# A change to a kernel

A Trainium2 kernel in raw Bass for eight cores. Each change is traced through the code before it is run; then its result is given, and at the end why.

## The inputs

From the reference program:

~~~python
kernel_name = 'mk_seq_preln_d1_jaxref_1024_809a32'
def setup_inputs(seed: int = 0):
    np.random.seed(seed)
    _w = jnp.asarray
    def _L0_attn_setup():
        import jax, jax.numpy as jnp
        import numpy as np
        B, T, D, H = (2, 2048, 1024, 16)
        Dh = D // H
        def _rope(q, k):
            t = q.shape[2]
            dh = q.shape[3]
            inv_freq = 1.0 / 10000.0 ** (jnp.arange(0, dh, 2, dtype=jnp.float32) / dh)
            pos = jnp.arange(t, dtype=jnp.float32)
            freqs = pos[:, None] * inv_freq[None, :]
            sin = jnp.sin(freqs)[None, None]
            cos = jnp.cos(freqs)[None, None]
            def rot(x):
                xe, xo = (x[..., ::2], x[..., 1::2])
                re = xe * cos - xo * sin
                ro = xe * sin + xo * cos
                return jnp.stack([re, ro], axis=-1).reshape(x.shape)
            return (rot(q), rot(k))
        key = jax.random.key(seed)
        k1, k2, k3 = jax.random.split(key, 3)
        s = 1.0 / np.sqrt(D)
        return {'x': jax.random.normal(k1, (B, T, D), dtype=jnp.float32), 'w_qkv': jax.random.normal(k2, (3 * D, D), dtype=jnp.float32) * s, 'b_qkv': jnp.zeros((3 * D,), dtype=jnp.float32), 'w_out': jax.random.normal(k3, (D, D), dtype=jnp.float32) * s, 'b_out': jnp.zeros((D,), dtype=jnp.float32)}
    _L0_attn_in = _L0_attn_setup()
    def _L0_ffn_setup():
        import jax, jax.numpy as jnp
        import numpy as np
        OUT_FEATURES = 512
        IN_FEATURES = 512
        def _unfold_tt(G1, G2):
            W = jnp.einsum('abcd,cefg->abefdg', G1, G2)
            return W.reshape(OUT_FEATURES, IN_FEATURES)
        key = jax.random.key(seed)
        ks = jax.random.split(key, 5)
        std = np.sqrt(2.0 / IN_FEATURES).astype(np.float32)
        x = jax.random.normal(ks[0], (8, 4096, 2 * IN_FEATURES), dtype=jnp.float32)
        G1_R = jax.random.uniform(ks[1], (1, 32, 4, 32), jnp.float32, -std, std)
        G2_R = jax.random.uniform(ks[2], (4, 16, 1, 16), jnp.float32, -std, std)
        G1_I = jax.random.uniform(ks[3], (1, 32, 4, 32), jnp.float32, -std, std)
        G2_I = jax.random.uniform(ks[4], (4, 16, 1, 16), jnp.float32, -std, std)
        bias_real = jnp.zeros((OUT_FEATURES,), jnp.float32)
        bias_imag = jnp.zeros((OUT_FEATURES,), jnp.float32)
        return {'x': x, 'G1_R': G1_R, 'G2_R': G2_R, 'G1_I': G1_I, 'G2_I': G2_I, 'bias_real': bias_real, 'bias_imag': bias_imag}
    _L0_ffn_in = _L0_ffn_setup()
    _d = {
        "L0_attn_x": _L0_attn_in["x"],
        "L0_attn_w_qkv": _L0_attn_in["w_qkv"],
        "L0_attn_b_qkv": _L0_attn_in["b_qkv"],
        "L0_attn_w_out": _L0_attn_in["w_out"],
        "L0_attn_b_out": _L0_attn_in["b_out"],
        "L0_ffn_G1_R": _L0_ffn_in["G1_R"],
        "L0_ffn_G2_R": _L0_ffn_in["G2_R"],
        "L0_ffn_G1_I": _L0_ffn_in["G1_I"],
        "L0_ffn_G2_I": _L0_ffn_in["G2_I"],
        "L0_ffn_bias_real": _L0_ffn_in["bias_real"],
        "L0_ffn_bias_imag": _L0_ffn_in["bias_imag"],
    }
    _x0 = _d["L0_attn_x"]
    _d["L0_attn_x"] = jax.random.normal(jax.random.fold_in(jax.random.key(seed), 1), (16, 2048, 1024), dtype=_x0.dtype)
    del _x0
    return _d
~~~

## The kernel

This version passes the check below. Parts that the changes do not touch are left out, as marked.

~~~python
import numpy as np
import contextlib
import ml_dtypes
import concourse.bass as bass
import concourse.mybir as mybir
from concourse.bass_utils import run_bass_kernel_spmd
F32 = mybir.dt.float32
BF16 = mybir.dt.bfloat16
AF = mybir.ActivationFunctionType
ALU = mybir.AluOpType
AX = mybir.AxisListType
NCORES = 8
D = 1024
DH = 64
NFREQ = 32
SPW = 512
EPS = 1e-5
MASKED = 30000.0
LAG = 4
NP, NPT, NX, NO, NH, NST = 3, 5, 3, 3, 2, 6
KR = 6
def _qk_perm():
    perm = np.zeros(2 * D, dtype=np.int64)
    r = 0
    for base in (0, D):
        for jb in range(4):
            for eo in (0, 1):
                for hm in range(4):
                    for i in range(NFREQ):
                        perm[r] = base + 64 * (4 * jb + hm) + 2 * i + eo
                        r += 1
    return perm
def _theta_tables(T):
    inv_freq = 1.0 / 10000.0 ** (np.arange(0, DH, 2, dtype=np.float64) / DH)
    pos = np.arange(T, dtype=np.float64)
    th = pos[None, :] * inv_freq[:, None]
    out = []
    for shift in (0.0, np.pi / 2):
        red = np.mod(th + shift + np.pi, 2 * np.pi) - np.pi
        hi = np.clip(red.astype(np.float32), -3.1415925, 3.1415925)
        out.append(np.tile(hi, (4, 1)))
    return out
def _host_consts(T):
    c = {}
    c["ident"] = np.eye(128, dtype=np.float32).astype(ml_dtypes.bfloat16)
    c["posmask"] = (np.triu(np.ones((128, 128), np.float32), k=1) * MASKED
                    ).astype(ml_dtypes.bfloat16)
    th = _theta_tables(T)
    c["th"] = np.stack([t.reshape(128, T // SPW, SPW) for t in th], axis=2
                       ).transpose(1, 0, 2, 3).copy()
    return c
def _beats(NB, TT):
    out = []
    for b in range(NB):
        for g in range(4):
            for tt in range(TT):
                nh = 4 if tt < 4 else 2 if tt < 8 else 1
                for h0 in range(0, 4, nh):
                    out.append((b, g, tt, h0, nh))
    return out
def _slot_parts(beat, i):
    b, g, tt, h0, nh = beat
    nk = 128 * (tt + 1)
    if nh == 4:
        return [(2 * i, 0, nk, 0), (2 * i + 1, 0, nk, SPW)]
    if nh == 2:
        return [(h0 + i, 0, nk, 0)]
    return [(h0, 0, 1024, 0)] if i == 0 else [(h0, 1024, nk - 1024, 0)]
NPRE = NX + NPT
NFIRST = 16
def _x_turn(n):
    return n if n < NX else n - NPT if n >= NPRE else None
def _x_before(n):
    r = _x_turn(n)
    if r is None or r < NX:
        return None
    return r - NX if r < 2 * NX else n - NX
class Plan:
    def __init__(self, NB, TT):
        self.NB, self.TT = NB, TT
        self.beats = beats = _beats(NB, TT)
        self.N = N = len(beats)
        self.first, self.last = {}, {}
        for k, (b, g, tt, h0, nh) in enumerate(beats):
            self.first.setdefault((b, g, tt), k)
            self.last[b, g, tt] = k
        self.EXP, self.JM = [], []
        self.SLOT, self.PREV = [], []
        ne = nj = at = 0
        user = [-1] * 6
        for bt in beats:
            nj += bt[4] == 1
            self.JM.append(nj)
            for i in range(2):
# ... lines 95 to 99 left out
                self.SLOT.append(SPW * at)
                self.PREV.append(max(user[at:at + need]))
                user[at:at + need] = [len(self.SLOT) - 1] * need
                at += need
        self.place()
    def place(self):
        NB, TT, N, beats = self.NB, self.TT, self.N, self.beats
        jobs = []
        where = {}
        def job(key, nominal, deadline, cost, *needs):
            jobs.append((nominal, deadline, cost, key, needs))
        def start(s):
            return self.first[s // 4, s % 4, 0] if s < 4 * NB else N
        def span_jobs(s, sp, nq, nv, dq, dv):
            b, g = s // 4, s % 4
            x = [(("XT", b, t), 1.5) for t in range(4 * sp, 4 * sp + 4)]
            for m in "QK":
                u = 8 * s + 2 * sp + (m == "K")
# ... lines 118 to 128 left out
        for s in range(4 * NB):
            b, g = s // 4, s % 4
            s0, sn = start(s), start(s + 1)
            if s == 0:
                for t in range(4):
                    job(("XT", 0, t), -60, -50, 0.7)
                span_jobs(0, 0, -50, -50, -40, -40)
                for t in range(4, 8):
                    job(("XT", 0, t), -40, -30, 0.7)
                span_jobs(0, 1, -30, -2, -8, 2)
                for t in range(8, 12):
                    job(("XT", 0, t), -6, 2, 0.7)
            span_jobs(s, 2, s0, s0 + LAG + 2, s0 + 7, s0 + 13)
            if s == 0:
                for t in range(12, 16):
                    job(("XT", 0, t), 2, 10, 0.7)
                job(("BO", 0), 24, 40, 1.75)
                job(("BO", 1), 24, 40, 1.75)
# ... lines 147 to 150 left out
            if g == 3 and b + 1 < NB:
                for t in range(TT):
                    last = ("F", 8 * s + 2 * (t // 4) + 1, 1)
                    vlast = ("V", s, t // 4, 1)
                    nom = (s0 - 16, s0 - 10, s0 + 7, s0 + 15)[t // 4] + 1.5 * (t % 4)
                    job(("XT", b + 1, t), nom, nom + 8, 0.7,
                        (last, 0.5), (vlast, 0.5))
            if g == 3:
                for t in range(TT):
                    nom = self.last[b, 3, t] + LAG + 3
                    dl = self.first[b + 1, 0, t] + LAG - 1 if b + 1 < NB else N
                    for h in range(2):
                        job(("OP", b, t, h), nom, dl, 1.95,
                            *([(("OP", b, t, 0), 0)] if h else []))
                    job(("X2", b, t), nom + 2.5, dl + 4, 0.7, (("OP", b, t, 1), 3.0),
                        *([(("FF", b, t - 1, 1), 0.5)] if t else []))
                    for h in range(2):
                        job(("FF", b, t, h), nom + 3.5, dl + 6, 1.95, (("X2", b, t), 1.0),
                            *([(("FF", b, t, 0), 0)] if h else []))
        jobs.sort(key=lambda j: j[0])
        self.fills = []
        self.at = at = {}
        self.pos = pos = where
        self.xorder = []
        self.lorder = []
        free = []
        credit = 0.0
        left = list(jobs)
        def put(k, half, key):
            at.setdefault((k, half), []).append(len(self.fills))
            pos[key] = k + 0.5 * half
            self.fills.append(key)
        def eligible(key, needs, now):
            if any(n not in pos or pos[n] + lag > now for n, lag in needs):
                return False
            if key[0] in ("XT", "OP") and (key[0] == "XT" or key[3] == 0):
                n = len(self.xorder)
                old = _x_before(n)
                if old is not None and (free[old] is None or free[old] + 2.0 > now):
                    return False
            if key[0] in ("XT", "X2") and len(self.lorder) >= NH:
                return pos[self.lorder[-NH]] + 2.0 <= now and pos[self.lorder[-1]] + 0.5 <= now
            return True
        def placed(k, half, key):
            put(k, half, key)
            now = k + 0.5 * half
            if key[0] == "XT":
                self.xorder.append(key)
                free.append(now - 0.5)
            if key[0] == "OP" and key[3] == 0:
                self.xorder.append(key[:3])
                free.append(None)
            if key[0] == "FF" and key[3] == 1:
                free[self.xorder.index(("OP",) + key[1:3])] = now + 2.5
            if key[0] in ("XT", "X2"):
                self.lorder.append(key[:3])
        span = []
        for bt in beats:
            b, g, tt, h0, nh = bt
            cols = 128 * (tt + 1) * nh
            span.append(max(2.3, cols / 960 + 0.3 + 0.9, cols / 1200 + 0.19 * nh + 0.9))
        tick = [0.0]
        for k in range(N + 80):
            tick += [tick[-1] + (span[k] if k < N else 3.0) / 2] * 1
            tick += [tick[-1] + (span[k] if k < N else 3.0) / 2] * 1
        def pace(h):
# ... lines 217 to 219 left out
            rate = total = 0.0
            for d in sorted(todo):
                total += todo[d]
                d2 = int(2 * d)
                if d2 > h + 120:
                    break
                if d2 > h + 1:
                    rate = max(rate, total / (tick[d2] - tick[h]))
                else:
                    rate = 1.0
            return rate
        k = -64
        while left or k < N + LAG + 1:
            for half in range(2):
                now = k + 0.5 * half
                inside = 0 <= k < N
                if inside:
                    h = 2 * k + half
                    credit += 1.04 * pace(h) * (tick[h + 1] - tick[h])
                else:
                    credit += 1.6 if k < 0 else 2.0
                q = k - LAG
                if half == 0 and 0 <= q < N and (beats[q][4] != 1 or beats[q][3] % 2):
                    put(k, 0, ("PV", q))
                credit = min(credit, 2.0 if inside else 2.5)
                here = len(at.get((k, half), []))
                for turn in range(here, 2 if inside else 99):
                    ready = [j for j in left if j[0] <= now and eligible(j[3], j[4], now)]
                    late = sorted((j for j in ready if j[1] <= now), key=lambda j: j[1])
                    soon = sorted(ready, key=lambda j: (j[1], j[0]))
                    if inside and turn > here and not late:
                        break
                    found = late[0] if late else soon[0] if soon and credit > 0 else None
                    if found is None:
                        break
                    left.remove(found)
                    placed(k, half, found[3])
                    credit -= found[2]
            k += 1
            assert k < N + 200, left[:5]
        self.K0 = min(kk for kk, _ in at) - 6
        self.K1 = k + 8
        for b in range(1, NB):
            for t in range(TT):
                assert pos["OP", b - 1, t, 1] < self.first[b, 0, t] + LAG, (b, t)
        for s in range(4 * NB):
            for sp in range(4):
                k0 = self.first[s // 4, s % 4, 4 * sp]
                assert pos["F", 8 * s + 2 * sp + 1, 1] <= k0 - 4.5 or s + sp == 0, (s, sp)
                assert pos["V", s, sp, 1] < k0 + LAG, (s, sp)
        self.num = {key: j for j, key in enumerate(self.fills)}
        self.nth = {}
        count = {}
        kind = {"F": "qe", "V": "ve", "XT": "xt", "X2": "xt", "OP": "x2", "FF": "y",
                "PV": "n", "BO": "bo"}
        for key in self.fills:
            c = kind[key[0]]
            count[c] = count.get(c, 0) + 1
            self.nth[key] = count[c]
        self.pv_of = {}
        for key in self.fills:
            if key[0] == "PV":
                q = key[1]
                self.pv_of[q] = key
                if beats[q][4] == 1:
                    self.pv_of[q - 1] = key
        self.others()
    def others(self):
        self.dve, self.act, self.pool, self.sp = {}, {}, {}, {}
        pool, sp, st, rs, ln = [], [], [], [], []
        done = {}
        for (k, half), ns in sorted(self.at.items()):
            for j in ns:
                key = self.fills[j]
                p = k + 0.5 * half
                if key[0] in ("F", "V", "XT", "X2"):
                    self.act.setdefault((k, half), []).append(key)
                if key[0] == "PV" and self.beats[key[1]][4] == 1:
                    self.act.setdefault((k, half), []).append(key)
                if key[0] in ("OP", "FF", "PV", "BO"):
                    self.dve.setdefault((k, half), []).append(key)
                if key[0] == "XT":
                    n = self.xorder.index(key)
                    st.append((p - 3.5, ("ST",) + key[1:3]))
                    (pool if n >= NFIRST else sp).append((p - 6.5, ("LD", n)))
                if key[0] == "OP" and key[3] == 0:
                    n = self.xorder.index(key[:3])
                    pool.append((p - 2.5, ("LD", n)))
                if key[0] in ("XT", "X2"):
                    rs.append((p - 2.0, ("RS",) + key))
                    ln.append((p - 1.0, ("LN",) + key))
                    if key[0] == "XT":
                        done[self.xorder.index(key)] = p - 0.5
                if key[0] == "FF" and key[3] == 1:
                    pool.append((p + 1.3, ("OUT",) + key[1:3]))
                if key[0] == "F" and key[2] == 1:
                    pool.append((p + 1.0, ("ROPE", key[1])))
                if key[0] == "V" and key[2] == 3 and key[3] == 1 and key[1] + 1 < 4 * self.NB:
                    pool.append((max(p, self.pos["F", 8 * key[1] + 7, 1]) + 1.5,
                                 ("W", key[1] + 1)))
                if key[0] == "PV" and key[1] == self.last[self.beats[key[1]][:3]]:
                    sp.append((p + 1.4, ("ON", key[1])))
        for got, where in ((st, self.dve), (rs + ln, self.act)):
            for p, key in reversed(sorted(got, key=lambda e: e[0])):
                where.setdefault((int(np.floor(p)), int(2 * p) % 2), []).insert(0, key)
        for k in range(self.N):
            sp.append((k + 1.3, ("PT", k)))
        for c in range(8):
            pool.append((6 + 1.5 * c, ("WO", c)))
        pool.append((3, ("FFLD", 0)))
        for i in range(8):
            pool.append((28 + 6 * i, ("UN", i)))
        load = {}
        for p, key in pool + sp:
            if key[0] == "LD":
                load[key[1]] = p
        for p, key in pool:
            if key[0] == "OUT":
                done[self.xorder.index(("OP",) + key[1:])] = p + 1.2
        for n in range(len(self.xorder)):
            load[n] = max(load[n], done.get(_x_before(n), -999) + 0.01,
                          load.get(n - 1, -999) + 0.001)
        pool, sp = ([(load[key[1]] if key[0] == "LD" else p, key) for p, key in order]
                    for order in (pool, sp))
        pool.sort(key=lambda e: e[0])
        sp.sort(key=lambda e: e[0])
        self.pool_order = [key for _, key in pool]
        self.sp_order = [key for _, key in sp]
        lds = [key[1] for key in self.pool_order if key[0] == "LD"]
        assert lds == sorted(lds) and lds[0] == NFIRST
        assert all(key[0] == "XT" for key in self.xorder[:NFIRST])
        lns = [key[1:] for at in sorted(self.act) for key in self.act[at] if key[0] == "LN"]
        assert lns == self.lorder, [(a, b_) for a, b_ in zip(lns, self.lorder) if a != b_][:4]
        roots = [key[1:] for at in sorted(self.act) for key in self.act[at] if key[0] == "RS"]
        assert roots == self.lorder, [(a, b_) for a, b_ in zip(roots, self.lorder) if a != b_][:4]
def build_nc(NB, T):
    TT = T // 128
    NSP = T // SPW
    P = Plan(NB, TT)
    beats, N, EXP, JM = P.beats, P.N, P.EXP, P.JM
    fills, num, nth = P.fills, P.num, P.nth
    NSTEP = 4 * NB
    nc = bass.Bass("TRN2", target_bir_lowering=False,
                   dynamic_dma_scratch_size=16384)
    d_x = nc.dram_tensor("x", [NB, T, D], F32, kind="ExternalInput").ap()
    d_w = nc.dram_tensor("wg", [4, D, 768], F32, kind="ExternalInput").ap()
    d_bcols = nc.dram_tensor("bcols", [128, 16], F32, kind="ExternalInput").ap()
    d_bv = nc.dram_tensor("bvcol", [128, 8], F32, kind="ExternalInput").ap()
    d_woutT = nc.dram_tensor("woutT", [D, D], F32, kind="ExternalInput").ap()
    d_bout = nc.dram_tensor("bout", [1, D], F32, kind="ExternalInput").ap()
    d_gg = nc.dram_tensor("cores", [2, 128, 576], F32, kind="ExternalInput").ap()
    d_fb = nc.dram_tensor("fb", [1, 1024], F32, kind="ExternalInput").ap()
    d_c = {k: nc.dram_tensor(k, list(v.shape),
                             BF16 if v.dtype == ml_dtypes.bfloat16 else F32,
                             kind="ExternalInput").ap()
           for k, v in _host_consts(T).items()}
    d_y = nc.dram_tensor("y", [NB, T, D], F32, kind="ExternalOutput").ap()
    es = contextlib.ExitStack()
    def sem(name):
        return es.enter_context(nc.semaphore(name))
    def sb(name, shape, dt=F32):
        return es.enter_context(nc.sbuf_tensor(name, shape, dt))
    with es:
        ident = sb("identS", [128, 128], BF16)
        posmask = sb("maskS", [128, 128], BF16)
        sel = [sb(f"selS{i}", [128, 128], BF16) for i in range(2)]
        biasT = sb("biasT", [128, D], BF16)
        bcols = sb("bcolsS", [128, 16])
        bvcol = sb("bvcolS", [128, 8], BF16)
        mn = sb("mnS", [128, 32])
        fac = sb("facS", [128, 16])
        part = [sb(f"partS{i}", [128, 130]) for i in range(2)]
        rcp = sb("rcpS", [128, 16])
        eps = sb("epsS", [128, 1])
        lnst = [sb(f"lnS{i}", [128, 16]) for i in range(NST)]
        c4 = sb("c4", [128, T], BF16)
        s4 = sb("s4", [128, T], BF16)
        wo = sb("woS", [128, 8 * D], BF16)
        wt = [sb(f"wtS{i}", [128, 2048], BF16) for i in range(2)]
        xT = sb("xT", [128, 8 * T], BF16)
        oT = sb("oT", [128, 8 * T], BF16)
        qS = sb("qS", [128, 4 * 2 * SPW], BF16)
        kS = sb("kS", [128, KR * 2 * SPW], BF16)
        vS = sb("vS", [128, KR * 16 * 65], BF16)
        wS = sb("wS", [128, 8 * 768], BF16)
        pS = [sb(f"pS{i}", [128, T], BF16) for i in range(NP)]
        ptS = [sb(f"ptS{i}", [128, T], BF16) for i in range(NPT)]
        onS = [sb(f"onS{i}", [128, 256], BF16) for i in range(NO)]
        xr = [sb(f"xr{i}", [128, D]) for i in range(NX)]
        xh = [sb(f"xh{i}", [128, D], BF16) for i in range(NH)]
        def xbuf(n):
            r = _x_turn(n)
            return ptS[n - NX].ap().bitcast(F32) if r is None else xr[r % NX].ap()
        x2T = sb("x2T", [128, D + 512], BF16)
        eo_f = sb("eoF", [128, 2 * SPW])
        eo_t = sb("eoT", [128, 2 * SPW])
        stg = sb("stg", [128, 2 * SPW], BF16)
        oT32 = oT.ap().bitcast(F32)
        th = [oT32[:, 1024 * s:1024 * s + 1024] for s in range(NSP)]
        un_u = oT32[:, 6144:6656]
        un_v = oT32[:, 6656:6720]
        un_p = oT32[:, 6720:7232]
        un_a = oT32[:, 7232:7744]
        bo_f = oT32[0:1, 5120:6144]
        sc = es.enter_context(nc.psum_tensor("sc", [128, 3 * 1024], F32))
        gb = [es.enter_context(nc.psum_tensor(f"gb{i}", [128, SPW], F32)) for i in range(2)]
        s_c, s_b, s_w, s_wo, s_g, s_fl = map(sem, ("s_c", "s_b", "s_w", "s_wo", "s_g", "s_fl"))
        s_th = [sem(f"s_th{s}") for s in range(NSP)]
        s_xl = [sem(f"s_xl{i}") for i in range(NX)]
        s_xp = [sem(f"s_xp{i}") for i in range(NPT)]
        s_x = [sem(f"s_xf{i}") for i in range(NX)]
        s_set, s_trig, s_un, s_wt, s_bo = map(
            sem, ("s_set", "s_trig", "s_un", "s_wt", "s_bo"))
        s_s, s_fill = sem("s_s"), sem("s_fill")
        s_qe, s_ve, s_xt, s_n, s_x2, s_y = map(
            sem, ("s_qe", "s_ve", "s_xt", "s_n", "s_x2", "s_y"))
        s_min, s_m, s_exp, s_fac, s_part, s_sum, s_rc = map(
            sem, ("s_min", "s_m", "s_exp", "s_fac", "s_part", "s_sum", "s_rc"))
        s_pt = [sem(f"s_pt{i}") for i in range(NPT)]
        s_on = [sem(f"s_on{i}") for i in range(NO)]
        s_rm, s_rp, s_rs = map(sem, ("s_rm", "s_rp", "s_rs"))
        s_bn, s_st, s_ln, s_rstd, s_xh = map(sem, ("s_bn", "s_st", "s_ln", "s_rstd", "s_xh"))
        s_out = [sem(f"s_out{i}") for i in range(NX)]
        kinds = {"F": s_qe, "V": s_ve, "XT": s_xt, "X2": s_xt, "OP": s_x2, "FF": s_y,
                 "PV": s_n, "BO": s_bo}
        def released(j):
            return kinds[fills[j][0]], nth[fills[j]]
        def slot(sl):
            return P.SLOT[sl]
        def x_loaded(n):
            r = _x_turn(n)
            if r is None:
                return s_xp[n - NX], 16
            if n < NFIRST:
                return s_x[r % NX], 16 * (r // NX + 1)
            return s_xl[r % NX], 16 * (r // NX - (NFIRST - NPT - 1 - r % NX) // NX)
        def x_load(e, n):
            kind, b, tt = P.xorder[n]
            old = _x_before(n)
            if old is not None:
                okind, ob, ott = P.xorder[old]
                if okind == "XT":
                    e.wait_ge(s_xh, P.lorder.index((okind, ob, ott)) + 1)
                else:
                    e.wait_ge(s_out[_x_turn(old) % NX], store_of[old])
            e.dma_start(out=xbuf(n), in_=d_x[b, 128 * tt:128 * tt + 128, :]
                        ).then_inc(x_loaded(n)[0], 16)
        out_count = {}
        store_of = {}
        for key in P.pool_order:
            if key[0] == "OUT":
                n = P.xorder.index(("OP",) + key[1:])
                r = _x_turn(n) % NX
                out_count[r] = out_count.get(r, 0) + 1
                store_of[n] = 16 * out_count[r]
        def rows(b, g, tt):
            return TT * (4 * b + g) + tt
        def on_landed(e, q):
            for r in range(NO):
                n = len([i for i in range(q + 1) if i % NO == r])
                if n > 0:
                    e.wait_ge(s_on[r], 16 * n)
# ... lines 482 to 488 left out
        def last_fill(s, sp):
            return max([num["F", 8 * s + 2 * sp + 1, 1], num["V", s, sp, 1]])
        block = es.enter_context(nc.Block())
        @block.sync
        def _(e):
# ... lines 494 to 505 left out
            for key in P.sp_order:
# ... lines 507 to 509 left out
                elif key[0] == "PT":
# ... lines 511 to 515 left out
                    e.wait_ge(s_exp, EXP[2 * k + 1])
                    if k >= NPT:
                        e.wait_ge(s_fill, num[P.pv_of[k - NPT]] + 1)
                    e.dma_start_transpose(
                        out=ptS[k % NPT].ap()[:, 0:w].rearrange("p (c q) -> p c q", q=128),
                        in_=pS[k % NP].ap()[:, 0:w]).then_inc(s_pt[k % NPT], 16)
                else:
                    b, g, tt, h0, nh = beats[key[1]]
# ... lines 524 to 533 left out
                    e.dma_start_transpose(
                        out=oT3[:, 2 * g:2 * g + 2, 128 * tt:128 * tt + 128],
                        in_=onS[q % NO].ap()).then_inc(s_on[q % NO], 16)
        @block.tensor
        def _(e):
# ... lines 539 to 566 left out
            def project(j, bank, u, eo):
                s, sp, m = u // 8, u // 2 % 4, u % 2
                if eo == 0:
                    if m == 0 and sp == 0:
                        e.wait_ge(s_w, 128 * (s + 1))
                    e.wait_ge(s_xt, nth["XT", s // 4, 4 * sp + 3])
                c0 = 256 * m + 128 * eo
                for c in range(8):
                    mm = e.matmul(bank[0:128, 0:SPW], w3[:, c, c0:c0 + 128],
                                  xT3[:, c, SPW * sp:SPW * sp + SPW],
                                  start=(c == 0), stop=(c == 7))
                mm.then_inc(s_fill, 1)
            def project_v(j, bank, s, sp, half):
                e.wait_ge(s_w, 128 * (s + 1))
                e.wait_ge(s_xt, nth["XT", s // 4, 4 * sp + 3])
                for t in range(2):
                    tt = 4 * sp + 2 * half + t
                    for c in range(8):
                        mm = e.matmul(bank[0:128, 256 * t:256 * t + 256],
                                      xT3[:, c, 128 * tt:128 * tt + 128],
                                      w3[:, c, 512:768],
                                      start=(c == 0), stop=(c == 7))
                mm.then_inc(s_fill, 1)
            def turn(j, bank, key):
                n = P.lorder.index(key)
                e.wait_ge(s_xh, n + 1)
                if n == 0:
                    e.wait_ge(s_c, 48)
                for c in range(8):
                    mm = e.transpose(bank.ap().bitcast(BF16)[0:128, 128 * c:128 * c + 128],
                                     xh[n % NH].ap()[:, 128 * c:128 * c + 128],
                                     ident.ap())
                mm.then_inc(s_fill, 1)
            def values(j, bank, q):
# ... lines 601 to 605 left out
                e.wait_ge(s_ve, nth["V", s, tt // 4, 1])
                for kq in sorted({kq for kq, _, _ in heads}):
                    e.wait_ge(s_pt[kq % NPT], 16 * (kq // NPT + 1))
                for n, (kq, h, c0) in enumerate(heads):
                    for c in range(tt + 1):
                        two = nh == 1
                        o = 65 * (2 * n + c // 8 if two else n)
                        mm = e.matmul(bank[0:128, o:o + 65],
                                      ptS[kq % NPT].ap()[:, 128 * (c0 + c):128 * (c0 + c) + 128],
                                      v4[:, (4 * s + c // 4) % KR, c % 4, h, :],
                                      start=(c % 8 == 0 if two else c == 0),
                                      stop=(c == tt or two and c == 7))
                mm.then_inc(s_fill, 1)
            def out_proj(j, bank, b, tt, half):
                if half == 0:
                    on_landed(e, rows(b, 3, tt))
                    e.wait_ge(s_bo, 2)
                for c in range(8):
                    e.matmul(bank[0:128, 0:SPW], oT3[:, c, 128 * tt:128 * tt + 128],
                             wo3[:, c, SPW * half:SPW * half + SPW],
                             start=(c == 0), stop=False)
                e.matmul(bank[0:128, 0:SPW], sel[0].ap(),
                         biasT.ap()[:, SPW * half:SPW * half + SPW],
                         start=False, stop=True).then_inc(s_fill, 1)
            def ffn(j, bank, b, tt, half):
                e.wait_ge(s_xt, nth["X2", b, tt])
                e.wait_ge(s_wt, 8)
                ws = (wt[0], wt[1]) if half == 0 else (wt[1], wt[0])
                for c in range(8):
                    x0 = 128 * c + (512 if c >= 4 and half == 0 else 0)
                    e.matmul(bank[0:128, 0:SPW], x2T.ap()[:, x0:x0 + 128],
                             ws[c // 4].ap()[:, SPW * (c % 4):SPW * (c % 4) + SPW],
                             start=(c == 0), stop=False)
                e.matmul(bank[0:128, 0:SPW], sel[1].ap(),
                         biasT.ap()[:, SPW * half:SPW * half + SPW],
                         start=False, stop=True).then_inc(s_fill, 1)
            def out_bias(j, bank, half):
                e.wait_ge(s_wo, 128)
                e.wait_ge(s_b, 32)
                for c in range(8):
                    mm = e.matmul(bank[0:1, 0:SPW], bvcol.ap()[:, c:c + 1],
                                  wo3[:, c, SPW * half:SPW * half + SPW],
                                  start=(c == 0), stop=(c == 7))
                mm.then_inc(s_fill, 1)
            def fill_half(k, half):
                for j in P.at.get((k, half), []):
# ... lines 652 to 657 left out
                    elif key[0] == "V":
                        project_v(j, bank, *key[1:])
                    elif key[0] in ("XT", "X2"):
                        turn(j, bank, key)
                    elif key[0] == "PV":
# ... lines 663 to 675 left out
        def _(e):
# ... lines 677 to 702 left out
                    w = parts[0][2]
                    e.tensor_reduce(m[:, i:i + 1], sc[0:128, slot(sl):slot(sl) + w],
                                    AX.X, ALU.min).then_inc(s_min, 1)
                if nh == 1 and i == 1:
                    e.wait_ge(s_min, sl + 1)
                    e.tensor_reduce(m[:, 2:3], m[:, 0:2], AX.X, ALU.min).then_inc(s_m, 1)
            def divide(key):
                nonlocal nrc, nsum
                b, g, tt, h0, nh = beats[key[1]]
                j, q = num[key], nth[key] - 1
                nh = max(nh, 2)
                first = 0 if nh == 4 else h0 // 2 * 2
                blk = rows(b, g, tt)
                two = beats[key[1]][4] == 1
                o = gb[j % 2][0:128, 0:65 * nh].rearrange("p (h w) -> p h w", h=nh)
                r = rcp.ap()[:, 4 * (q % 4):4 * (q % 4) + nh]
                if two:
                    nsum += 1
                    o = gb[j % 2][0:128, 0:260].rearrange("p (h n w) -> p h n w", h=2, n=2)[
                        :, :, 1, :]
                    e.wait_ge(s_part, 2 * nsum)
                    e.tensor_tensor(o, o, part[nsum % 2].ap().rearrange(
                        "p (h w) -> p h w", h=2), ALU.add).then_inc(s_sum, 1)
                    e.wait_ge(s_sum, nsum)
                else:
                    e.wait_ge(s_fill, j + 1)
                e.reciprocal(r.rearrange("p (h w) -> p h w", w=1), o[:, :, 64:65]
                             ).then_inc(s_rc, 1)
                nrc += 1
                if blk >= NO:
                    e.wait_ge(s_on[blk % NO], 16 * (blk // NO))
                e.wait_ge(s_rc, nrc)
                e.tensor_tensor(
                    onS[blk % NO].ap()[:, 64 * first:64 * (first + nh)].rearrange(
                        "p (h w) -> p h w", h=nh),
                    o[:, :, 0:64],
                    r.rearrange("p (h w) -> p h w", w=1).to_broadcast([128, nh, 64]),
                    ALU.mult).then_inc(s_n, 1)
            def statistics(key):
                nonlocal nbn
                n = P.lorder.index(key)
                xn = P.xorder.index(key if key[0] == "XT" else ("OP",) + key[1:])
                a = lnst[n % NST].ap()
                x = xbuf(xn)
                if key[0] == "XT":
                    e.wait_ge(*x_loaded(xn))
                else:
                    e.wait_ge(s_x2, nth["OP", key[1], key[2], 1])
                if n >= NST:
                    e.wait_ge(s_xh, n - NST + 1)
                for h in range(2):
                    e.bn_stats(a[:, 6 * h:6 * h + 6], x[:, 512 * h:512 * h + 512]
                               ).then_inc(s_bn, 1)
                    nbn += 1
                e.wait_ge(s_bn, nbn)
                e.bn_aggr(a[:, 12:14], a[:, 0:12].rearrange("p (c f) -> p c f", f=6)
                          ).then_inc(s_bn, 1)
                nbn += 1
                e.wait_ge(s_bn, nbn)
                e.tensor_scalar(a[:, 12:13], a[:, 12:13], -1.0, None, ALU.mult
                                ).then_inc(s_st, 1)
            def residual(key):
                j = num[key]
                b, tt, half = key[1:]
                xn = P.xorder.index(key[:3])
                x = xbuf(xn)[:, SPW * half:SPW * half + SPW]
                if half == 0:
                    e.wait_ge(*x_loaded(xn))
                e.wait_ge(s_fill, j + 1)
                e.tensor_tensor(x, x, gb[j % 2][0:128, 0:SPW], ALU.add).then_inc(s_x2, 1)
                if half == 1:
                    statistics(("X2", b, tt))
            def result(key):
                j = num[key]
                b, tt, half = key[1:]
                x = xbuf(P.xorder.index(("OP", b, tt)))[:, SPW * half:SPW * half + SPW]
                e.wait_ge(s_fill, j + 1)
                e.tensor_tensor(x, x, gb[j % 2][0:128, 0:SPW], ALU.add).then_inc(s_y, 1)
            def bias_row(key):
                j, half = num[key], key[1]
                e.wait_ge(s_fill, j + 1)
                e.wait_ge(s_g, 16)
                e.wait_ge(s_set, 7)
                e.tensor_tensor(biasT.ap()[0:1, SPW * half:SPW * half + SPW],
                                gb[j % 2][0:1, 0:SPW],
                                bo_f[:, SPW * half:SPW * half + SPW], ALU.add
                                ).then_inc(s_bo, 1)
            def between(k, half):
                for key in P.dve.get((k, half), []):
                    if key[0] == "PV":
                        divide(key)
                    elif key[0] == "ST":
                        statistics(("XT",) + key[1:])
                    elif key[0] == "OP":
                        residual(key)
                    elif key[0] == "FF":
                        result(key)
                    else:
                        bias_row(key)
            for k in range(P.K0, P.K1):
                for half in range(2):
                    if 0 <= k < N:
                        minimum(k, half)
                    between(k, half)
        @block.scalar
        def _(e):
            npart = 0
            def trig(s):
                e.wait_ge(s_th[s], 16)
                e.activation(out=s4.ap()[:, SPW * s:SPW * s + SPW], in_=th[s][:, 0:512],
                             func=AF.Sin).then_inc(s_trig, 1)
                e.activation(out=c4.ap()[:, SPW * s:SPW * s + SPW], in_=th[s][:, 512:1024],
                             func=AF.Sin).then_inc(s_trig, 1)
            def exponentials(k, i):
                b, g, tt, h0, nh = beats[k]
                sl = 2 * k + i
                m = mn.ap()[:, 8 * (k % 4):8 * (k % 4) + 8]
                if i == 0 and k >= NP:
                    e.wait_ge(s_pt[(k - NP) % NPT], 16 * ((k - NP) // NPT + 1))
                if nh == 1 and i == 1:
                    e.wait_ge(s_m, JM[k])
                else:
                    e.wait_ge(s_min, sl + 1)
                for h, k0, w, col in _slot_parts(beats[k], i):
                    at = k0 + (h - h0) * 128 * (tt + 1)
                    mc = 2 * i if nh == 1 else h - h0
                    e.activation(out=pS[k % NP].ap()[:, at:at + w],
                                 in_=sc[0:128, slot(sl) + col:slot(sl) + col + w],
                                 func=AF.Exp, scale=-1.0, bias=m[:, mc:mc + 1]
                                 ).then_inc(s_exp, 1)
                if nh == 1 and i == 1:
                    f = fac.ap()[:, k % 16:k % 16 + 1]
                    e.activation(out=f, in_=m[:, 0:1], func=AF.Exp, scale=-1.0,
                                 bias=m[:, 2:3]).then_inc(s_fac, 1)
            def rescale(key):
                nonlocal npart
                j, q = num[key], key[1]
                e.wait_ge(s_fac, JM[q])
                e.wait_ge(s_fill, j + 1)
                if npart >= 2:
                    e.wait_ge(s_sum, npart - 1)
                for n in range(2):
                    kq = q - 1 + n
                    e.activation(out=part[(npart + 1) % 2].ap()[:, 65 * n:65 * n + 65],
                                 in_=gb[j % 2][0:128, 130 * n:130 * n + 65], func=AF.Copy,
                                 scale=fac.ap()[:, kq % 16:kq % 16 + 1]).then_inc(s_part, 1)
                npart += 1
            def projected(key):
                j = num[key]
                u, eo = key[1:]
                g, m = u // 8 % 4, u % 2
                if (u, eo) == (2, 0):
                    for s in range(1, NSP):
                        trig(s)
                e.wait_ge(s_fill, j + 1)
                if u == 0 and eo == 0:
                    e.wait_ge(s_set, 7)
                if eo == 0 and u > 0:
                    e.wait_ge(s_rp, u)
                bc = 8 * m + 2 * g + eo
                e.activation(out=eo_f.ap()[:, SPW * eo:SPW * eo + SPW],
                             in_=gb[j % 2][0:128, 0:SPW], func=AF.Identity,
                             bias=bcols.ap()[:, bc:bc + 1],
                             scale=-0.125 if m == 0 else 1.0).then_inc(s_qe, 1)
            def valued(key):
                j = num[key]
                s, sp, half = key[1:]
                e.wait_ge(s_fill, j + 1)
                old = s - 1 if sp >= 2 else s - 2
                if old >= 0:
                    e.wait_ge(s_fill, num["PV", P.last[old // 4, old % 4, TT - 1]] + 1)
                e.activation(out=v4[:, (4 * s + sp) % KR, 2 * half:2 * half + 2, :, 0:64],
                             in_=gb[j % 2][0:128, 0:SPW].rearrange(
                                 "p (t h w) -> p t h w", t=2, h=4),
                             func=AF.Copy).then_inc(s_ve, 1)
            def turned(key):
# ... lines 879 to 882 left out
                e.wait_ge(s_fill, j + 1)
                if kind == "XT":
                    e.activation(out=xT3[:, :, 128 * tt:128 * tt + 128], in_=src,
                                 func=AF.Copy).then_inc(s_xt, 1)
                else:
                    prev = P.lorder[:P.lorder.index(key)]
                    x2 = [p for p in prev if p[0] == "X2"]
                    if x2:
                        e.wait_ge(s_fill, num[("FF",) + x2[-1][1:] + (1,)] + 1)
# ... lines 892 to 896 left out
            def deviation(key):
                n = P.lorder.index(key)
                a = lnst[n % NST].ap()
                e.wait_ge(s_st, n + 1)
                e.activation(out=a[:, 14:15], in_=a[:, 13:14], func=AF.Ln, bias=eps.ap()
                             ).then_inc(s_ln, 1)
                e.wait_ge(s_ln, n + 1)
                e.activation(out=a[:, 14:15], in_=a[:, 14:15], func=AF.Exp, scale=-0.5
                             ).then_inc(s_rstd, 1)
                e.wait_ge(s_rstd, 2 * n + 1)
                e.activation(out=a[:, 15:16], in_=a[:, 12:13], func=AF.Copy,
                             scale=a[:, 14:15]).then_inc(s_rstd, 1)
            def normalise(key):
                n = P.lorder.index(key)
                xn = P.xorder.index(key if key[0] == "XT" else ("OP",) + key[1:])
                a = lnst[n % NST].ap()
                e.wait_ge(s_rstd, 2 * n + 2)
                if n >= NH:
                    e.wait_ge(s_fill, num[P.lorder[n - NH]] + 1)
                e.activation(out=xh[n % NH].ap(), in_=xbuf(xn), func=AF.Identity,
                             scale=a[:, 14:15], bias=a[:, 15:16]).then_inc(s_xh, 1)
            def between(k, half, early):
                for key in P.act.get((k, half), []):
                    if (key[0] in ("RS", "LN", "PV")) != early:
                        continue
# ... lines 922 to 941 left out
        def _(e):
            nrm = nun = 0
            def load_w(s):
                if s > 0:
                    e.wait_ge(s_fill, last_fill(s - 1, 3) + 1)
                for c in range(8):
                    e.dma_start(out=w3[:, c, :], in_=d_w[s % 4, 128 * c:128 * c + 128, :]
                                ).then_inc(s_w, 16)
# ... lines 950 to 1013 left out
            for key in P.pool_order:
# ... lines 1015 to 1032 left out
                else:
                    b, tt = key[1:]
                    n = P.xorder.index(("OP", b, tt))
                    e.wait_ge(s_y, nth["FF", b, tt, 1])
                    e.dma_start(out=d_y[b, 128 * tt:128 * tt + 128, :], in_=xbuf(n)
                                ).then_inc(s_out[_x_turn(n) % NX], 16)
            for r in range(NX):
                e.wait_ge(s_out[r], 16 * out_count[r])
    return nc
def kernel(L0_attn_x, L0_attn_w_qkv, L0_attn_b_qkv, L0_attn_w_out, L0_attn_b_out,
           L0_ffn_G1_R, L0_ffn_G2_R, L0_ffn_G1_I, L0_ffn_G2_I,
           L0_ffn_bias_real, L0_ffn_bias_imag):
    x = np.ascontiguousarray(np.asarray(L0_attn_x, dtype=np.float32))
    B, T, _ = x.shape
    NB = B // NCORES
    perm = _qk_perm()
    wT = np.asarray(L0_attn_w_qkv, np.float32).T
    wqk = wT[:, perm]
    bq = np.asarray(L0_attn_b_qkv, np.float32)
    shared = {
        "wg": np.stack([np.concatenate([wqk[:, 256 * g:256 * g + 256],
                                        wqk[:, D + 256 * g:D + 256 * g + 256],
                                        wT[:, 2 * D + 256 * g:2 * D + 256 * g + 256]], axis=1)
                        for g in range(4)]),
        "bcols": np.ascontiguousarray(bq[perm].reshape(16, 128).T),
        "bvcol": np.ascontiguousarray(bq[2 * D:].reshape(8, 128).T),
        "woutT": np.ascontiguousarray(np.asarray(L0_attn_w_out, np.float32).T),
        "bout": np.asarray(L0_attn_b_out, np.float32).reshape(1, D),
        "fb": np.concatenate([np.asarray(L0_ffn_bias_real, np.float32),
                              np.asarray(L0_ffn_bias_imag, np.float32)]).reshape(1, 1024),
    }
    cores = []
    for g1, g2 in ((L0_ffn_G1_R, L0_ffn_G2_R), (L0_ffn_G1_I, L0_ffn_G2_I)):
        u = np.asarray(g1, np.float32)[0].transpose(1, 2, 0).reshape(4, 4, 8, 32)
        u = np.broadcast_to(u.transpose(2, 0, 1, 3)[:, None], (8, 16, 4, 4, 32))
        v = np.asarray(g2, np.float32)[:, :, 0, :].transpose(2, 0, 1)
        v = np.broadcast_to(v[None], (8, 16, 4, 16))
        cores.append(np.concatenate([u.reshape(128, 512), v.reshape(128, 64)], axis=1))
    shared["cores"] = np.stack(cores)
    for k, v in _host_consts(T).items():
        shared[k] = v
    nc = build_nc(NB, T)
    in_maps = []
    for c in range(NCORES):
        m = dict(shared)
        m["x"] = np.ascontiguousarray(x[NB * c:NB * (c + 1)])
        in_maps.append(m)
    res = run_bass_kernel_spmd(nc, in_maps, core_ids=list(range(NCORES)))
    return np.concatenate([np.asarray(r["y"]) for r in res.results], axis=0)
~~~

## The check

Each version is built for the chip and then run in the instruction-level simulator with its race detector on. The run must end, and the outputs must be finite and agree with the reference within bounds. A version can fail by a data race, a semaphore race, a deadlock, NaN or inf, wrong values, a read of memory that it has not written, or a refusal by the build. The simulator fills memory that was never written with NaN and refuses most reads of bytes that still belong to an earlier tile. The race detector takes semaphore waits and drains, with what follows from them, as order. Queue order serves between TensorE's matmuls and transposes, except in the row-tile case below; on another engine it does not order a compute instruction's write after an earlier compute instruction's read, whatever the distance. It also counts as data races, when nothing orders them, two engines on one PSUM bank and 32-partition quadrant, reads included; two matmuls from different row tiles of one tiling mode into one bank and quadrant; and two Pool instructions in which different Q7 cores both read or both write the same 16 partitions, the cores being counted from each operand's start partition. A wait on an engine's compute instruction covers its earlier compute instructions. Most reads of SBUF or PSUM bytes last written under another tensor's name are refused, padding included.

## Change 1, to the kernel above

~~~diff
--- before.py
+++ after.py
@@ -17,7 +17,7 @@
 EPS = 1e-5
 MASKED = 30000.0
 LAG = 4
-NP, NPT, NX, NO, NH, NST = 3, 5, 3, 3, 2, 6
+NP, NPT, NX, NO, NH, NST = 3, 5, 4, 3, 2, 6
 KR = 6
 def _qk_perm():
     perm = np.zeros(2 * D, dtype=np.int64)
@@ -319,9 +319,6 @@
                                  ("W", key[1] + 1)))
                 if key[0] == "PV" and key[1] == self.last[self.beats[key[1]][:3]]:
                     sp.append((p + 1.4, ("ON", key[1])))
-        for got, where in ((st, self.dve), (rs + ln, self.act)):
-            for p, key in reversed(sorted(got, key=lambda e: e[0])):
-                where.setdefault((int(np.floor(p)), int(2 * p) % 2), []).insert(0, key)
         for k in range(self.N):
             sp.append((k + 1.3, ("PT", k)))
         for c in range(8):
@@ -339,6 +336,10 @@
         for n in range(len(self.xorder)):
             load[n] = max(load[n], done.get(_x_before(n), -999) + 0.01,
                           load.get(n - 1, -999) + 0.001)
+        st = [(max(p, load[self.xorder.index(("XT",) + key[1:])] + 1.0), key) for p, key in st]
+        for got, where in ((st, self.dve), (rs + ln, self.act)):
+            for p, key in reversed(sorted(got, key=lambda e: e[0])):
+                where.setdefault((int(np.floor(p)), int(2 * p) % 2), []).insert(0, key)
         pool, sp = ([(load[key[1]] if key[0] == "LD" else p, key) for p, key in order]
                     for order in (pool, sp))
         pool.sort(key=lambda e: e[0])
@@ -360,7 +361,7 @@
     fills, num, nth = P.fills, P.num, P.nth
     NSTEP = 4 * NB
     nc = bass.Bass("TRN2", target_bir_lowering=False,
-                   dynamic_dma_scratch_size=16384)
+                   dynamic_dma_scratch_size=8192)
     d_x = nc.dram_tensor("x", [NB, T, D], F32, kind="ExternalInput").ap()
     d_w = nc.dram_tensor("wg", [4, D, 768], F32, kind="ExternalInput").ap()
     d_bcols = nc.dram_tensor("bcols", [128, 16], F32, kind="ExternalInput").ap()
~~~

### Trace

1. The hunks, in order.
 - `NX` goes 3 to 4: one more `xr` tile, one more semaphore each in `s_xl`, `s_x` and `s_out`, and new values from `NPRE`, `_x_turn` and `_x_before`.
 - The loop that inserts `st` into `self.dve` and `rs + ln` into `self.act` is removed from its early place.
 - It returns after the `load` loop, with each ST position raised to at least `load + 1.0`.
 - `dynamic_dma_scratch_size` goes 16384 to 8192.

2. Does the extra tile fit? `xr[3]` is 1024 fp32, 4096 bytes per partition. The scratch gives back 8192, so the demand falls by 4096. The Trainium skill puts the Pool queue's descriptor rings in that carveout and names overflow as a hang cause. The visible Pool loads are row copies: an x tile has 128 rows of 4096 bytes. Nothing printed shows an overflow.

3. Do buffer turns agree with their predecessors? `NPRE` is 9.
 - n=0..3 use xr0..3, and n=4..8 use ptS0..4.
 - n=9 has r=4, slot 0, old=0; n=12 has r=7, slot 3, old=3.
 - n=13 has r=8, slot 0, old=9; n=16 has r=11, slot 3, old=12.
 - Every old load has the same slot, so the indexing closes.

4. Are the load counts right on both issuers? On SP, slot 0 receives n=0, 9, 13 and waits for 16, 32, 48. Slot 3 receives n=3 and 12, so 16 and 32. For n=16, `x_loaded` gives s_xl[3], 16*(2-(10-3)//4)=16, the first Pool load there. For n=17, r=12 gives 16*(3-10//4)=16 on slot 0. The formula follows `NX`.

5. Can a reload overwrite live data? An XT predecessor is freed by `s_xh`, incremented by `normalise`, its last reader. An OP predecessor is freed by `s_out` at `store_of`, rebuilt from Pool order per slot. The final `out_count[r]` needs all four slots: the 16 OPs of the last batch are consecutive in `xorder`, so each slot gets four.

6. Does the opening survive the move? For n=4, load is about p-6.5 and ST stays max(p-3.5, p-5.5)=p-3.5. For n=9, old=0 lies far back. `K0` is six beats before the first fill, enough. Load positions and XT positions both rise with n, so STs stay in XT order, and equal positions keep list order.

7. Does a late ST block its own load? Take the tightest middle case: an XT whose old buffer held an OP, FF half 1 at q. `free` is q+2.5, so p is at least q+4.5. OUT is at q+1.3, load at q+2.51, and ST at q+3.51, or p-0.99. The Vector queue passes `result` before that ST, so the store and load can proceed.

8. Does ACT wait on that ST too early? RS is at p-2.0, one beat before it, so ACT may pause there. The Vector queue must finish beat p-2 and the first minimum of p-1. With full 1024-column slots in a 3072-column ring, that minimum reuses the slot of beat p-3, whose exponential precedes the RS. A `divide` with `s_part` in that gap would need `rescale`, which follows RS when both share a half-beat. A cycle is possible if such a placement arises; PE's score order and `pace` are left out.

9. Can statistics change order against `lorder`? `deviation` waits `s_st` n+1, a count. X2 statistics run at OP half 1, at least 3.0 before X2. An XT delayed to p-0.99 followed closely by an X2 could see that X2's statistics first, letting ACT read an unwritten `lnst`. The asserts cover LN and RS only. However, `("FF", b, t - 1, 1)` gates X2 one at a time, and XT(1,*) deadlines (s0+15 to s0+23 or so at most) are well before the OP deadlines from first[1,0,t]+3, so XTs are preferred when ready. Whether a crossing appears depends on left-out span jobs and pacing.

10. Are the last trips safe? After XT(1,15) no ST remains. OP, X2 and FF follow each other, with stores counted per slot. The extra three semaphores keep the total below the 256 on the core, of which some are reserved.

11. Weighing: slots, counts and space all close. The riskiest access is ACT's read of `lnst` after the delayed ST; `e.wait_ge(s_st, n + 1)` closes it provided Vector order matches `lorder`. A cycle or crossing in the interleaved stretch remains possible but is not shown by the printed lines, and the ST move holds statistics until after their load position. The forecast is a pass, held with modest confidence; a deadlock would be the nearest failure.

Verdict before the run: it passes the check (chance of passing: 56 in 100).

### Result

The version failed with a data race.

~~~text
RaceCondition: Single-core race (core 0)
WRITE(lnS1) without proper synchronization with prior op READ(lnS1) which is Activation instruction #810, but this WRITE is only synchronized with Activation instructions through #806.
Prior Instruction I-19635 : ACT Activation out=[dt.float32@lnS1_set+15:[[16, 128], [1, 1]]] in=[dt.float32@lnS1_set+12:[[16, 128], [1, 1]], 0, dt.float32@lnS1_set+14:[[16, 128], [1, 1]], 0] func=ActivationFunctionType.Copy  update:S[s_rstd]++1
Current Instruction I-15486 : DVE BNStatsAggregate out=[dt.float32@lnS1_set+12:[[16, 128], [1, 2]]] in=[dt.float32@lnS1_set:[[16, 128], [1, 12]]]  update:S[s_bn]++1
~~~

## Trying a fix

Step 9 found it: `deviation` waits `s_st` at n + 1 while the delayed ST likely let another statistic supply that count, so the `Copy` into column 15 read `lnS1` before its own `bn_aggr`. The wait must count Vector order; step 8's late ST needs a cap.

~~~diff
--- before.py
+++ after.py
@@ -337,8 +337,12 @@
             load[n] = max(load[n], done.get(_x_before(n), -999) + 0.01,
                           load.get(n - 1, -999) + 0.001)
-        st = [(max(p, load[self.xorder.index(("XT",) + key[1:])] + 1.0), key) for p, key in st]
+        st = [(min(max(p, load[self.xorder.index(("XT",) + key[1:])] + 1.0), p + 1.5), key)
+              for p, key in st]
         for got, where in ((st, self.dve), (rs + ln, self.act)):
             for p, key in reversed(sorted(got, key=lambda e: e[0])):
                 where.setdefault((int(np.floor(p)), int(2 * p) % 2), []).insert(0, key)
+        self.storder = [("XT" if key[0] == "ST" else "X2",) + key[1:3]
+                        for at in sorted(self.dve) for key in self.dve[at]
+                        if key[0] == "ST" or key[0] == "OP" and key[3] == 1]
         pool, sp = ([(load[key[1]] if key[0] == "LD" else p, key) for p, key in order]
                     for order in (pool, sp))
@@ -899,5 +903,5 @@
                 n = P.lorder.index(key)
                 a = lnst[n % NST].ap()
-                e.wait_ge(s_st, n + 1)
+                e.wait_ge(s_st, P.storder.index(key) + 1)
                 e.activation(out=a[:, 14:15], in_=a[:, 13:14], func=AF.Ln, bias=eps.ap()
                              ).then_inc(s_ln, 1)
~~~

`storder` walks the same lists as `between` on the Vector engine, so each `deviation` waits for its own statistics even where the orders cross. The cap p + 1.5 puts ST no later than RS, in the same half-beat at worst, which removes the step 8 cycle. A stricter wait could still expose a deadlock through left-out fills, or a second fault behind the race; a pass is more likely than not. Chance of passing: 77 in 100.

The patched version passed the check.

The pass confirms the wait by Vector order together with the cap; neither was run alone, nor was the patched version run on a chip. It cures the fault: each `deviation` waits for its own tile's statistics. It gives up part of the change, since `p + 1.5` can put an ST before its load. The forecast's "removes the step 8 cycle" is unproven: no run showed that cycle. The run reported no fault at any other wait.

## Why change 1 failed

The deciding rule comes from the code: a counting semaphore says how many statistics are done, not whose. Before the change the two orders agreed closely enough for the check to pass, with ST fixed at `p - 3.5`, but no assert held them together. A chip would be harmed, since `deviation` can use statistics left by turn n-6.

The trace in hindsight. Step 9 raised this crossing, then discounted it: "XTs are preferred when ready". That concerns the order of fills, which `lorder` records, not whether DVE meets an ST before or after `residual` at half 1. Its deadlines are also wrong: XT(1,*) run from s0-8 to s0+27.5. The printed nominals overlap: XT(1,8) to XT(1,15) at s0+7 to s0+19.5, OP(0,0) at s0+7 and its X2 at s0+9.5. Two placement rules inside that stretch, with `assert roots == self.lorder` and the LN assert but none for statistics, should have weighed more than that preference.

It also speaks of "an unwritten `lnst`"; in a reused slot the bytes are stale, not unwritten. Step 11 then closes the access with `e.wait_ge(s_st, n + 1)` on a condition never established.

Step 7 allows an ST at p-0.99, after its RS at p-2.0. No run shows the cycle suspected in step 8; the patched version caps ST at the position of RS. The slot and count arithmetic of steps 3 and 4 recounts correctly.

To carry over. When a change moves one of two producers that share a counting semaphore, list the producer's order across both kinds and compare it with the order in which the consumer numbers its waits; asserts on the consumer's order do not cover the producer's.
